# PSUM bank assignment in the selective-scan phase: two banks for the B broadcast, and the output projection sharing a bank with the input projection

A Trainium2 kernel in raw Bass, reviewed for correctness before it was run.

## The reference

~~~python
import numpy as np
import jax
import jax.numpy as jnp
def _softmax(x, axis=-1):
    return jax.nn.softmax(x, axis=axis)
def _gelu(x):
    return jax.nn.gelu(x, approximate=True)
def _silu(x):
    return jax.nn.silu(x)
def _sigmoid(x):
    return jax.nn.sigmoid(x)
def _layernorm(x, axis=-1, eps=1e-05):
    m = jnp.mean(x, axis=axis, keepdims=True)
    v = jnp.var(x, axis=axis, keepdims=True)
    return (x - m) / jnp.sqrt(v + eps)
def _scatter_add(tgt, idx, src, axis=0):
    return tgt.at[idx].add(src)
def _segment_sum(src, seg, n):
    return jax.ops.segment_sum(src, seg, n)
kernel_name = 'mk_recurrent_d1_jaxref_r8_fcbeb9'
def setup_inputs(seed: int=0):
    np.random.seed(seed)
    _w = jnp.asarray
    def _L0_attn_setup():
        import jax, jax.numpy as jnp
        import numpy as np
        import math
        D_MODEL = 128
        D_INNER = 256
        D_HALF = D_INNER // 2
        D_STATE = 16
        D_CONV = 4
        DT_RANK = 64
        B_SZ = 4
        L = 256
        def _dw_conv(x, w, b):
            y = jax.lax.conv_general_dilated(x, w, window_strides=(1,), padding='SAME', feature_group_count=x.shape[-1], dimension_numbers=('NWC', 'WIO', 'NWC'))
            return y + b
        def _selective_scan(u, delta, A, Bc, Cc, D):
            b, l, d = u.shape
            n = A.shape[1]
            def step(h, inp):
                d_t, u_t, B_t, C_t = inp
                dA = jnp.exp(d_t[..., None] * A)
                h = dA * h + (d_t * u_t)[..., None] * B_t[:, None, :]
                y = jnp.einsum('bdn,bn->bd', h, C_t)
                return (h, y)
            h0 = jnp.zeros((b, d, n), u.dtype)
            xs = (jnp.moveaxis(delta, 1, 0), jnp.moveaxis(u, 1, 0), jnp.moveaxis(Bc, 1, 0), jnp.moveaxis(Cc, 1, 0))
            _, ys = jax.lax.scan(step, h0, xs)
            return jnp.moveaxis(ys, 0, 1) + u * D
        key = jax.random.key(seed)
        ks = jax.random.split(key, 12)
        x = jax.random.normal(ks[0], (B_SZ, L, D_MODEL), jnp.float32)
        W_in = jax.random.normal(ks[1], (D_MODEL, D_INNER), jnp.float32) * D_MODEL ** (-0.5)
        conv_x_w = jax.random.normal(ks[2], (D_CONV, 1, D_HALF), jnp.float32) * D_CONV ** (-0.5)
        conv_x_b = jnp.zeros((D_HALF,), jnp.float32)
        conv_z_w = jax.random.normal(ks[3], (D_CONV, 1, D_HALF), jnp.float32) * D_CONV ** (-0.5)
        conv_z_b = jnp.zeros((D_HALF,), jnp.float32)
        W_xdbl = jax.random.normal(ks[4], (D_HALF, DT_RANK + 2 * D_STATE), jnp.float32) * D_HALF ** (-0.5)
        dt_init_std = DT_RANK ** (-0.5)
        W_dt = jax.random.uniform(ks[5], (DT_RANK, D_HALF), jnp.float32, -dt_init_std, dt_init_std)
        rand_vals = jax.random.uniform(ks[6], (D_HALF,))
        dt_bias = jnp.exp(rand_vals * (math.log(0.1) - math.log(0.001)) + math.log(0.001))
        dt_bias = jnp.clip(dt_bias, 0.0001)
        inv_dt = dt_bias + jnp.log(-jnp.expm1(-dt_bias))
        D = jnp.ones((D_HALF,), jnp.float32)
        W_out = jax.random.normal(ks[7], (D_INNER, D_MODEL), jnp.float32) * D_INNER ** (-0.5)
        b_out = jnp.zeros((D_MODEL,), jnp.float32)
        return dict(x=x, W_in=W_in, conv_x_w=conv_x_w, conv_x_b=conv_x_b, conv_z_w=conv_z_w, conv_z_b=conv_z_b, W_xdbl=W_xdbl, W_dt=W_dt, inv_dt=inv_dt, D=D, W_out=W_out, b_out=b_out)
    _L0_attn_in = _L0_attn_setup()
    def _L0_ffn_setup():
        import jax, jax.numpy as jnp
        import numpy as np
        DIM = 128
        DEPTH = 6
        HEADS = 16
        DIM_HEAD = 64
        WINDOW = 32
        INNER = HEADS * DIM_HEAD
        DIM_INNER = int(DIM * 4 * 2 / 3)
        QK_SCALE = 8.0
        def shift_tokens(t):
            a, s = jnp.split(t, 2, -1)
            s = jnp.pad(s, ((0, 0), (1, 0), (0, 0)))[:, :-1]
            return jnp.concatenate([a, s], -1)
        def l2norm(t):
            return t / jnp.maximum(jnp.linalg.norm(t, axis=-1, keepdims=True), 1e-12)
        def rotate_half(x):
            x1, x2 = jnp.split(x, 2, -1)
            return jnp.concatenate([-x2, x1], -1)
        def rotary_tables(n):
            half = jnp.arange(0, DIM_HEAD, 2, dtype=jnp.float32)
            inv_freq = 1.0 / 10000.0 ** (half / DIM_HEAD)
            t = jnp.arange(n, dtype=jnp.float32)
            freqs = t[:, None] * inv_freq[None, :]
            freqs = jnp.concatenate([freqs, freqs], -1)
            base_scale = (half + 0.4 * DIM_HEAD) / (1.4 * DIM_HEAD)
            power = (t - n // 2) / (WINDOW // 2)
            scale = base_scale[None, :] ** power[:, None]
            scale = jnp.concatenate([scale, scale], -1)
            return (freqs, scale)
        def local_attention(q, k, v):
            b, h, n, d = q.shape
            w = WINDOW
            nw = n // w
            bq = q.reshape(b, h, nw, w, d)
            bk = k.reshape(b, h, nw, w, d)
            bv = v.reshape(b, h, nw, w, d)
            def look(t):
                p = jnp.pad(t, ((0, 0), (0, 0), (1, 0), (0, 0), (0, 0)))
                return jnp.concatenate([p[:, :, :nw], p[:, :, 1:]], axis=3)
            bk2, bv2 = (look(bk), look(bv))
            seq = jnp.arange(n).reshape(nw, w)
            seq_p = jnp.pad(seq, ((1, 0), (0, 0)), constant_values=-1)
            jt = jnp.concatenate([seq_p[:nw], seq_p[1:]], axis=1)
            it = seq[:, :, None]
            jb = jt[:, None, :]
            mask = (it < jb) | (it > jb + w) | (jb == -1)
            sim = jnp.einsum('bhwie,bhwje->bhwij', bq, bk2) * QK_SCALE
            sim = jnp.where(mask, -jnp.finfo(sim.dtype).max, sim)
            attn = jax.nn.softmax(sim, -1)
            out = jnp.einsum('bhwij,bhwje->bhwie', attn, bv2)
            return out.reshape(b, h, n, d)
        def attn_layer(x, Wqkv, qs, ksc, Wo):
            b, n, _ = x.shape
            qkv = x @ Wqkv
            q, k, v = jnp.split(qkv, 3, -1)
            sh = lambda t: t.reshape(b, n, HEADS, DIM_HEAD).transpose(0, 2, 1, 3)
            q, k, v = (sh(q), sh(k), sh(v))
            q = l2norm(q) * qs
            k = l2norm(k) * ksc
            freqs, scale = rotary_tables(n)
            cos, sin = (jnp.cos(freqs), jnp.sin(freqs))
            q = q * cos * scale + rotate_half(q) * sin * scale
            inv = 1.0 / scale
            k = k * cos * inv + rotate_half(k) * sin * inv
            out = local_attention(q, k, v)
            out = out.transpose(0, 2, 1, 3).reshape(b, n, INNER)
            return out @ Wo
        def ffn_layer(x, g, bln, W1, b1, W2, b2):
            mu = x.mean(-1, keepdims=True)
            var = ((x - mu) ** 2).mean(-1, keepdims=True)
            xn = (x - mu) / jnp.sqrt(var + 1e-05) * g + bln
            hg = xn @ W1 + b1
            a, gate = jnp.split(hg, 2, -1)
            return a * jax.nn.gelu(gate, approximate=False) @ W2 + b2
        key = jax.random.key(seed)
        ks = jax.random.split(key, 8)
        B, N = (2, 256)
        init = lambda k, shape: jax.random.normal(k, shape, jnp.float32) * 0.02
        return {'x': jax.random.normal(ks[0], (B, N, DIM), jnp.float32), 'Wqkv': init(ks[1], (DEPTH, DIM, 3 * INNER)), 'q_scale': jnp.ones((DEPTH, DIM_HEAD), jnp.float32), 'k_scale': jnp.ones((DEPTH, DIM_HEAD), jnp.float32), 'Wo': init(ks[2], (DEPTH, INNER, DIM)), 'ln_g': jnp.ones((DEPTH, DIM), jnp.float32), 'ln_b': jnp.zeros((DEPTH, DIM), jnp.float32), 'W1': init(ks[3], (DEPTH, DIM, 2 * DIM_INNER)), 'b1': jnp.zeros((DEPTH, 2 * DIM_INNER), jnp.float32), 'W2': init(ks[4], (DEPTH, DIM_INNER, DIM)), 'b2': jnp.zeros((DEPTH, DIM), jnp.float32)}
    _L0_ffn_in = _L0_ffn_setup()
    _d = {'L0_attn_x': _L0_attn_in['x'], 'L0_attn_W_in': _L0_attn_in['W_in'], 'L0_attn_conv_x_w': _L0_attn_in['conv_x_w'], 'L0_attn_conv_x_b': _L0_attn_in['conv_x_b'], 'L0_attn_conv_z_w': _L0_attn_in['conv_z_w'], 'L0_attn_conv_z_b': _L0_attn_in['conv_z_b'], 'L0_attn_W_xdbl': _L0_attn_in['W_xdbl'], 'L0_attn_W_dt': _L0_attn_in['W_dt'], 'L0_attn_inv_dt': _L0_attn_in['inv_dt'], 'L0_attn_D': _L0_attn_in['D'], 'L0_attn_W_out': _L0_attn_in['W_out'], 'L0_attn_b_out': _L0_attn_in['b_out'], 'L0_ffn_Wqkv': _L0_ffn_in['Wqkv'], 'L0_ffn_q_scale': _L0_ffn_in['q_scale'], 'L0_ffn_k_scale': _L0_ffn_in['k_scale'], 'L0_ffn_Wo': _L0_ffn_in['Wo'], 'L0_ffn_ln_g': _L0_ffn_in['ln_g'], 'L0_ffn_ln_b': _L0_ffn_in['ln_b'], 'L0_ffn_W1': _L0_ffn_in['W1'], 'L0_ffn_b1': _L0_ffn_in['b1'], 'L0_ffn_W2': _L0_ffn_in['W2'], 'L0_ffn_b2': _L0_ffn_in['b2']}
    _x0 = _d['L0_attn_x']
    _d['L0_attn_x'] = jax.random.normal(jax.random.fold_in(jax.random.key(seed), 1), (16, 256, 128), dtype=_x0.dtype)
    del _x0
    return _d
def reference(L0_attn_x, L0_attn_W_in, L0_attn_conv_x_w, L0_attn_conv_x_b, L0_attn_conv_z_w, L0_attn_conv_z_b, L0_attn_W_xdbl, L0_attn_W_dt, L0_attn_inv_dt, L0_attn_D, L0_attn_W_out, L0_attn_b_out, L0_ffn_Wqkv, L0_ffn_q_scale, L0_ffn_k_scale, L0_ffn_Wo, L0_ffn_ln_g, L0_ffn_ln_b, L0_ffn_W1, L0_ffn_b1, L0_ffn_W2, L0_ffn_b2):
    def _L0_attn_ref(x, W_in, conv_x_w, conv_x_b, conv_z_w, conv_z_b, W_xdbl, W_dt, inv_dt, D, W_out, b_out):
        import jax, jax.numpy as jnp
        import numpy as np
        import math
        D_MODEL = 128
        D_INNER = 256
        D_HALF = D_INNER // 2
        D_STATE = 16
        D_CONV = 4
        DT_RANK = 64
        B_SZ = 4
        L = 256
        def _dw_conv(x, w, b):
            y = jax.lax.conv_general_dilated(x, w, window_strides=(1,), padding='SAME', feature_group_count=x.shape[-1], dimension_numbers=('NWC', 'WIO', 'NWC'))
            return y + b
        def _selective_scan(u, delta, A, Bc, Cc, D):
            b, l, d = u.shape
            n = A.shape[1]
            def step(h, inp):
                d_t, u_t, B_t, C_t = inp
                dA = jnp.exp(d_t[..., None] * A)
                h = dA * h + (d_t * u_t)[..., None] * B_t[:, None, :]
                y = jnp.einsum('bdn,bn->bd', h, C_t)
                return (h, y)
            h0 = jnp.zeros((b, d, n), u.dtype)
            xs = (jnp.moveaxis(delta, 1, 0), jnp.moveaxis(u, 1, 0), jnp.moveaxis(Bc, 1, 0), jnp.moveaxis(Cc, 1, 0))
            _, ys = jax.lax.scan(step, h0, xs)
            return jnp.moveaxis(ys, 0, 1) + u * D
        xz = x @ W_in
        xs, z = jnp.split(xz, 2, axis=-1)
        A = -jnp.tile(jnp.arange(1, D_STATE + 1, dtype=jnp.float32), (D_HALF, 1))
        xs = jax.nn.silu(_dw_conv(xs, conv_x_w, conv_x_b))
        z = jax.nn.silu(_dw_conv(z, conv_z_w, conv_z_b))
        x_dbl = xs @ W_xdbl
        dt_low, Bc, Cc = jnp.split(x_dbl, [DT_RANK, DT_RANK + D_STATE], axis=-1)
        dt = dt_low @ W_dt + inv_dt
        delta = jax.nn.softplus(dt + inv_dt)
        y = _selective_scan(xs, delta, A, Bc, Cc, D)
        y = jnp.concatenate([y, z], axis=-1)
        return y @ W_out + b_out
    def _L0_ffn_ref(x, Wqkv, q_scale, k_scale, Wo, ln_g, ln_b, W1, b1, W2, b2):
        import jax, jax.numpy as jnp
        import numpy as np
        DIM = 128
        DEPTH = 6
        HEADS = 16
        DIM_HEAD = 64
        WINDOW = 32
        INNER = HEADS * DIM_HEAD
        DIM_INNER = int(DIM * 4 * 2 / 3)
        QK_SCALE = 8.0
        def shift_tokens(t):
            a, s = jnp.split(t, 2, -1)
            s = jnp.pad(s, ((0, 0), (1, 0), (0, 0)))[:, :-1]
            return jnp.concatenate([a, s], -1)
        def l2norm(t):
            return t / jnp.maximum(jnp.linalg.norm(t, axis=-1, keepdims=True), 1e-12)
        def rotate_half(x):
            x1, x2 = jnp.split(x, 2, -1)
            return jnp.concatenate([-x2, x1], -1)
        def rotary_tables(n):
            half = jnp.arange(0, DIM_HEAD, 2, dtype=jnp.float32)
            inv_freq = 1.0 / 10000.0 ** (half / DIM_HEAD)
            t = jnp.arange(n, dtype=jnp.float32)
            freqs = t[:, None] * inv_freq[None, :]
            freqs = jnp.concatenate([freqs, freqs], -1)
            base_scale = (half + 0.4 * DIM_HEAD) / (1.4 * DIM_HEAD)
            power = (t - n // 2) / (WINDOW // 2)
            scale = base_scale[None, :] ** power[:, None]
            scale = jnp.concatenate([scale, scale], -1)
            return (freqs, scale)
        def local_attention(q, k, v):
            b, h, n, d = q.shape
            w = WINDOW
            nw = n // w
            bq = q.reshape(b, h, nw, w, d)
            bk = k.reshape(b, h, nw, w, d)
            bv = v.reshape(b, h, nw, w, d)
            def look(t):
                p = jnp.pad(t, ((0, 0), (0, 0), (1, 0), (0, 0), (0, 0)))
                return jnp.concatenate([p[:, :, :nw], p[:, :, 1:]], axis=3)
            bk2, bv2 = (look(bk), look(bv))
            seq = jnp.arange(n).reshape(nw, w)
            seq_p = jnp.pad(seq, ((1, 0), (0, 0)), constant_values=-1)
            jt = jnp.concatenate([seq_p[:nw], seq_p[1:]], axis=1)
            it = seq[:, :, None]
            jb = jt[:, None, :]
            mask = (it < jb) | (it > jb + w) | (jb == -1)
            sim = jnp.einsum('bhwie,bhwje->bhwij', bq, bk2) * QK_SCALE
            sim = jnp.where(mask, -jnp.finfo(sim.dtype).max, sim)
            attn = jax.nn.softmax(sim, -1)
            out = jnp.einsum('bhwij,bhwje->bhwie', attn, bv2)
            return out.reshape(b, h, n, d)
        def attn_layer(x, Wqkv, qs, ksc, Wo):
            b, n, _ = x.shape
            qkv = x @ Wqkv
            q, k, v = jnp.split(qkv, 3, -1)
            sh = lambda t: t.reshape(b, n, HEADS, DIM_HEAD).transpose(0, 2, 1, 3)
            q, k, v = (sh(q), sh(k), sh(v))
            q = l2norm(q) * qs
            k = l2norm(k) * ksc
            freqs, scale = rotary_tables(n)
            cos, sin = (jnp.cos(freqs), jnp.sin(freqs))
            q = q * cos * scale + rotate_half(q) * sin * scale
            inv = 1.0 / scale
            k = k * cos * inv + rotate_half(k) * sin * inv
            out = local_attention(q, k, v)
            out = out.transpose(0, 2, 1, 3).reshape(b, n, INNER)
            return out @ Wo
        def ffn_layer(x, g, bln, W1, b1, W2, b2):
            mu = x.mean(-1, keepdims=True)
            var = ((x - mu) ** 2).mean(-1, keepdims=True)
            xn = (x - mu) / jnp.sqrt(var + 1e-05) * g + bln
            hg = xn @ W1 + b1
            a, gate = jnp.split(hg, 2, -1)
            return a * jax.nn.gelu(gate, approximate=False) @ W2 + b2
        for i in range(DEPTH):
            x = attn_layer(shift_tokens(x), Wqkv[i], q_scale[i], k_scale[i], Wo[i]) + x
            x = ffn_layer(shift_tokens(x), ln_g[i], ln_b[i], W1[i], b1[i], W2[i], b2[i]) + x
        return x
    x = L0_attn_x
    xn = _layernorm(x, axis=-1)
    s = _L0_attn_ref(xn, L0_attn_W_in, L0_attn_conv_x_w, L0_attn_conv_x_b, L0_attn_conv_z_w, L0_attn_conv_z_b, L0_attn_W_xdbl, L0_attn_W_dt, L0_attn_inv_dt, L0_attn_D, L0_attn_W_out, L0_attn_b_out)
    g = _silu(_L0_ffn_ref(xn, L0_ffn_Wqkv, L0_ffn_q_scale, L0_ffn_k_scale, L0_ffn_Wo, L0_ffn_ln_g, L0_ffn_ln_b, L0_ffn_W1, L0_ffn_b1, L0_ffn_W2, L0_ffn_b2))
    x = x + s * g
    return x
_drawn_inputs = setup_inputs
def setup_inputs(seed=0):
    import zlib
    import numpy as np
    out = dict(_drawn_inputs(seed))
    spreads = {'L0_attn_conv_x_b': (0.0, 0.325),
     'L0_attn_conv_z_b': (0.0, 2.0),
     'L0_attn_D': (1.0, 0.6),
     'L0_attn_b_out': (0.0, 2.0),
     'L0_ffn_q_scale': (1.0, 0.6),
     'L0_ffn_k_scale': (1.0, 0.6),
     'L0_ffn_ln_g': (1.0, 0.6),
     'L0_ffn_ln_b': (0.0, 0.8),
     'L0_ffn_b1': (0.0, 0.8),
     'L0_ffn_b2': (0.0, 0.1)}
    factors = {'L0_attn_W_xdbl': 5.262,
     'L0_attn_W_dt': 8.0,
     'L0_attn_inv_dt': 7.51,
     'L0_ffn_W1': 5.052,
     'L0_ffn_W2': 4.97,
     'L0_attn_conv_z_w': 8.0}
    for name, (base, spread) in spreads.items():
        noise = np.random.default_rng([zlib.crc32(name.encode()), seed]).standard_normal(out[name].shape)
        drawn = base * np.exp(spread * noise) if base else spread * noise
        out[name] = jnp.asarray(drawn.astype(out[name].dtype))
    for name, factor in factors.items():
        out[name] = (out[name] * factor).astype(out[name].dtype)
    return out
~~~

## The kernel before

This version passed the check below.

Parts that the change does not touch are left out, as marked.

~~~python
from contextlib import ExitStack
import numpy as np
import concourse.bass as bass
from concourse import mybir
ALU = mybir.AluOpType
ACT = mybir.ActivationFunctionType
AX_X = mybir.AxisListType.X
F32 = mybir.dt.float32
F32R = mybir.dt.float32r
P = 128
BATCH, SEQ, DIM = 16, 256, 128
TOKENS = BATCH * SEQ
GB = 2
GT = GB * SEQ
GROUPS = TOKENS // GT
TILES = TOKENS // P
DEPTH, HEADS, DH, WINDOW = 6, 16, 64, 32
INNER = HEADS * DH
PAIRS = HEADS // 2
FF = int(DIM * 4 * 2 / 3)
FCH = [(0, 128), (128, 128), (256, FF - 256)]
D_STATE, DT_RANK, D_CONV = 16, 64, 4
QK_SCALE = 8.0
MASKED = -1e30
R_LOG2 = 24
NBLK = 2 * PAIRS
STEPS = PAIRS * GB
UW = 2 * P + WINDOW
V_QS, V_KS, V_G, V_B, V_B2, V_B1A, V_B1G, NVEC = 0, 1, 2, 3, 4, 5, 8, 11
M_CXW, M_CZW, M_CXB, M_CZB, M_DT2, M_D, M_BO, NMV = 0, 4, 8, 9, 10, 11, 12, 13
CREDIT = 1
NH = 4
VW = INNER // 4
QUADS = PAIRS // 2
KSLOT = 2
NSQ = 8
KUP = float(2 ** (R_LOG2 // 2))
ITEMS = DEPTH * GROUPS
CHUNKS = 8
WC = 512
W1C = FF
ROLES = ("prev2", "prev", "cur", "next")
BANK_STEPS = [[("prev2", "dn", 0, 4), ("next", "qk", 0, 5)],
# ... lines 44 to 58 left out
WO_STEP, NWO = 2, 4
V_STEPS = {1: ("cur", 4), 3: ("cur", 5), 5: ("cur", 6), 7: ("cur", 7),
           9: ("next", 0), 11: ("next", 1), 13: ("next", 2), 15: ("next", 3)}
QUAD_STEPS = {1: ("cur", 3), 5: ("next", 0), 8: ("next", 1), 13: ("next", 2)}
SPREAD_STEPS = {0: ("cur", 3), 4: ("cur", 4), 5: ("cur", 5), 7: ("cur", 6), 9: ("cur", 7),
                11: ("next", 0), 12: ("next", 1), 14: ("next", 2)}
SCALE_STEPS = {13: [("next", 0)], 15: [("next", 1)], 1: [("cur", 2)], 3: [("cur", 3)], 6: [("cur", 4)],
               8: [("cur", 5)], 10: [("cur", 6)], 12: [("cur", 7)]}
SCORE_TILES = [(0, 0, 0), (1, 32, 32), (2, P, P - WINDOW), (3, P + 64, P + 32)]
HALVES = np.arange(DH).reshape(2, DH // 2).T.reshape(-1)
BANK_USES = [use for step in BANK_STEPS for use in step]
BANK_OF = {use[1:3]: use[3] for use in BANK_USES}
def build(nc, x_in, W_in, W_xdbl, W_dt, W_out, mvec, Wqkv, Wo, W1, W2, lvec, tabs_c, mask_c, ident_c,
          headsum_c, statepick_c, out):
    ctx = ExitStack()
    with ctx:
        def sb(name, shape, dt=F32):
            return ctx.enter_context(nc.sbuf_tensor(name, shape, dt))
        def sem(name):
            return ctx.enter_context(nc.semaphore(name))
# ... lines 79 to 121 left out
        lvq = sb("lvq", [P, 2])
        mv = sb("mv", [P, NMV])
        st = rsum[:, 0:4 * TILES].rearrange("p (a t) -> p a t", t=TILES)
        eps = sb("eps", [P, 1])
        bank = [ctx.enter_context(nc.psum_tensor(f"bank{i}", [P, GT], F32)) for i in range(8)]
        k_dram = nc.dram_tensor("k_scratch", (2, 2, 4, GT), F32, kind="Internal").ap()
        s_dram = nc.dram_tensor("s_scratch", (P, TOKENS), F32, kind="Internal").ap()
# ... lines 129 to 134 left out
        statepick = vt_f[:, 0:32 * P].rearrange("p (n c) -> p n c", c=P)
        pick_B, pick_C = wqk_h, wqk_l
        xd_h = (rkb_r[0:96, 0, :], xn_h[0:96, :])
        xd_l = (rkb_r[0:96, 1, :], xn_l[0:96, :])
        w_in = ab[:, 0, 0, 0:2 * P]
        w_xdbl = ab[:, 0, 1, 0:DT_RANK + 2 * D_STATE]
        w_dt = ab[:, 1, 0, 0:P]
        w_out = ab[:, 1, 1, 0:2 * P]
        PADW = SEQ + D_CONV - 1
        pad_x = sm[:, 0, :, 0:PADW]
        pad_z = sm[:, 1, :, 0:PADW]
        ct = [rot[:, i, :] for i in range(4)]
        u, z_act, delta, du = ([rot[:, i, :], rot[:, i + 1, :]] for i in (4, 6, 9, 11))
        xd, yy = rot[:, 8, :], rot[:, 13, :]
        sp = [rot[:, 14 + i, :] for i in range(2)]
        hst = [wide[:, i, :] for i in range(NH)]
        hC = [wide[:, NH + i, :] for i in range(4)]
        s_out = gg[:, 2, :]
        dA = [sq[:, i, :] for i in range(4)]
        dBu = [sq[:, 4 + i, :] for i in range(4)]
        B_sb = [pr[:, i, :, 0:SEQ] for i in range(2)]
        C_sb = [gg[:, i, :] for i in range(2)]
        consts_in = sem("consts_in")
# ... lines 158 to 166 left out
        consts_made = sem("consts_made")
        m_proj, m_pad, m_conv, m_silu, m_xdbl, m_xd = (sem(f"m_{n}") for n in ("proj", "pad", "conv", "silu", "xdbl", "xd"))
        m_dt, m_soft, m_soft2, m_softl, m_delta, m_B, m_C = (
            sem(f"m_{n}") for n in ("dt", "soft", "soft2", "softl", "delta", "B", "C"))
        m_Bs, m_Cs, m_dA, m_dBu, m_scan, m_hC, m_acc, m_y, m_s, m_sout, m_sdma = (
            sem(f"m_{n}") for n in ("Bs", "Cs", "dA", "dBu", "scan", "hC", "acc", "y", "s", "sout", "sdma"))
        m_cv, m_rl, m_du = (sem(f"m_{n}") for n in ("cv", "rl", "du"))
# ... lines 174 to 196 left out
        NCONST = 11
# ... lines 198 to 246 left out
        def three_pass(eng, o, wh, wl, ah, al):
            eng.matmul(o, wh, ah, start=True, stop=False)
            eng.matmul(o, wl, ah, start=False, stop=False)
            return eng.matmul(o, wh, al, start=False, stop=True)
        def after(eng, what, g, per, k):
            if not isinstance(g, int):
# ... lines 253 to 255 left out
        def state_groups(eng, group):
            group(0, 0, True)
            with eng.Fori(0, (GROUPS - 2) // 2) as h:
                group(eng.snap(h * 2 + 1), 1, True)
                group(eng.snap(h * 2 + 2), 0, True)
            group(GROUPS - 1, 1, False)
        def settle(eng):
            eng.wait_ge(consts_made, 1)
        def seqs(ap):
            return ap.rearrange("p (b t) -> p b t", b=GB)
        def qk_chunk(t, a):
# ... lines 267 to 277 left out
        def _(sp_e):
            sp_e.dma_start(xtok, x_in.rearrange("b (t p) c -> p (b t) c", p=P)).then_inc(xtok_in, 16)
            for dst, src in ((ident[:, :], ident_c), (w_in, W_in), (mv[:, :], mvec),
                             (w_xdbl, W_xdbl), (w_dt[0:DT_RANK, :], W_dt),
                             (w_out[:, :].rearrange("p (t c) -> p t c", t=2), W_out.rearrange("(t p) c -> p t c", p=P)),
                             (statepick[0:96, :, :], statepick_c), (lv_all[:, :], lvec),
                             (tab[:, :, :], tabs_c), (mask[:, :], mask_c), (headsum[:, :, :], headsum_c)):
                sp_e.dma_start(dst, src).then_inc(consts_in, 16)
            with sp_e.Fori(0, GROUPS) as g:
                sp_e.wait_ge(m_sout, g + 1)
                sp_e.dma_start(s_dram[:, bass.ds(g * GT, GT)], s_out).then_inc(m_sdma, 16)
            sp_e.wait_ge(m_sdma, 16 * GROUPS)
            def load_chunk(layer, c):
# ... lines 291 to 316 left out
            def turn(n, o, par, gs, kind, l):
# ... lines 318 to 344 left out
                def shift(q):
                    added = held(sp_e, n.n[1] + (q + 1))
                    src = seqs(xT[:, bass.ds(gs[1] * GT, GT)])
                    sp_e.wait_ge(at_add, added)
                    sp_e.dma_start(seqs(xs)[0:64], src[0:64]).then_inc(xs_in, 16)
                    sp_e.dma_start(seqs(xs)[64:128, :, 1:SEQ], src[64:128, :, 0:SEQ - 1]).then_inc(xs_in, 16)
                for s in range(16):
                    if nxt is not None:
                        swap(s, nxt)
                    if s == 5 and prev is not None:
                        shift(prev)
                    if s == 3 and cur is not None:
                        keep_k_norms(1, cur)
                    if s == 10 and nxt is not None:
                        keep_k_norms(0, nxt)
                    if s in SPREAD_STEPS and group_of(SPREAD_STEPS[s][0], o) is not None:
                        spread_k_norm(SPREAD_STEPS[s][1], group_of(SPREAD_STEPS[s][0], o))
                    if kind == "load" and s in (8, 9):
                        load_chunk(nl, s - 8)
                    if kind == "T0" and s in (1, 3, 5, 9, 12, 14):
                        load_chunk(nl, 2 + (1, 3, 5, 9, 12, 14).index(s))
                    if kind == "T1" and s == 7:
                        sp_e.wait_ge(at_out, n.n[4])
                        load_wo(nl)
                    if kind == "T2" and s == 4:
                        sp_e.wait_ge(f_dn, n.n[1] - 1)
                        load_w2(nl)
            for c in range(CHUNKS):
                load_chunk(0, c)
            load_wo(0)
            load_w2(0)
            flow(sp_e, turn, (1, 2, 4, 8, 16), (64,))
            sp_e.wait_ge(f_add, ITEMS + CREDIT)
            sp_e.dma_start(xtok, x_in.rearrange("b (t p) c -> p (b t) c", p=P)).then_inc(s_in, 16)
            sp_e.dma_start(rotw[:, TOKENS:2 * TOKENS], s_dram[:, :]).then_inc(s_in, 16)
            ov = out.rearrange("b (t p) c -> p (b t) c", p=P)
            with sp_e.Fori(0, GROUPS) as g:
                sp_e.wait_ge(g_out, g + 1 + CREDIT)
                sp_e.dma_start(ov[:, bass.ds(g * 4, 4), :], xtok[:, bass.ds(g * 4, 4), :]).then_inc(out_dma, 16)
            sp_e.wait_ge(out_dma, 16 * GROUPS)
        @block.tensor
        def _(pe):
            pe.wait_ge(consts_in, 16 * NCONST)
            pe.wait_ge(ln0_xn, 1)
            for t in range(TILES):
                if t >= 16 and t % 4 == 0:
                    pe.wait_ge(ln0_xT, t // 4 - 3)
                mm = pe.transpose(bank[t // 4 % 4][:, t % 4 * P:t % 4 * P + P], xtok[:, t, :], ident[:, :])
                if t % 4 == 3:
                    mm.then_inc(ln0_tr, 1)
            pe.wait_ge(ln0_xT, GROUPS)
            def prelude(part, g, par):
                if part == "proj":
                    for i in range(2):
                        after(pe, m_pad, g, 2, i - 1)
                        pe.matmul(bank[i][:, :], w_in[:, i * P:i * P + P], xT[:, bass.ds(g * GT, GT)], start=True,
                                  stop=True).then_inc(m_proj, 1)
                if part == "xdbl":
                    after(pe, m_silu, g, 2, 1)
                    after(pe, m_xsplit, g, 1, 0)
                    pe.matmul(bank[2][0:96, :], w_xdbl, u[par], start=True, stop=True).then_inc(m_xdbl, 1)
                if part == "dt":
                    after(pe, m_xd, g, 1, 1)
                    after(pe, m_soft, g, 1, 0)
                    after(pe, m_rl, g, 1, 0)
                    pe.matmul(bank[3][:, :], w_dt[0:DT_RANK, :], xd[0:DT_RANK, :], start=True, stop=True)\
                        .then_inc(m_dt, 1)
            def add_state(n, g):
                after(pe, m_hC, g, D_STATE, n + 1)
                if n == 0:
                    after(pe, m_y, g, 1, 0)
                pe.matmul(bank[7][:, :], ident[:, :], hC[n % 4], start=(n == 0), stop=(n == D_STATE - 1)).then_inc(m_acc, 1)
            def state_out(g, par):
                after(pe, m_y, g, 1, 1)
                after(pe, m_sout, g, 1, 0)
                pe.matmul(bank[6][:, :], w_out[:, 0:P], yy, start=True, stop=False)
                pe.matmul(bank[6][:, :], w_out[:, P:2 * P], z_act[par], start=False, stop=True).then_inc(m_s, 1)
            def group(g, par, more):
                before = g - 1 if isinstance(g, int) else pe.snap(g - 1)
                following = g + 1 if isinstance(g, int) else pe.snap(g + 1)
                after(pe, m_xsplit, g, 1, 1)
                for n in range(D_STATE):
                    after(pe, m_Bs, g, D_STATE, n)
                    pe.matmul(bank[4][:, :], pick_B[0:96, n, :], xd_h[par], start=True, stop=False)
                    pe.matmul(bank[4][:, :], pick_B[0:96, n, :], xd_l[par], start=False, stop=True).then_inc(m_B, 1)
                    after(pe, m_Cs, g, D_STATE, n)
                    pe.matmul(bank[5][:, :], pick_C[0:96, n, :], xd_h[par], start=True, stop=False)
                    pe.matmul(bank[5][:, :], pick_C[0:96, n, :], xd_l[par], start=False, stop=True).then_inc(m_C, 1)
                    if n >= 3:
                        add_state(n - 3, g)
                    elif not isinstance(g, int) or g > 0:
                        add_state(n + 13, before)
                    if n == 4 and (not isinstance(g, int) or g > 0):
                        state_out(before, 1 - par)
                    if more and n in (1, 8, 11):
                        prelude({1: "proj", 8: "xdbl", 11: "dt"}[n], following, 1 - par)
            for part in ("proj", "xdbl", "dt"):
                prelude(part, 0, 0)
            state_groups(pe, group)
            for n in (13, 14, 15):
                add_state(n, GROUPS - 1)
            state_out(GROUPS - 1, 1)
            pe.wait_ge(consts_made, 1)
            pe.wait_ge(m_sout, GROUPS)
            def turn(n, o, par, gs, kind, l):
                prev2, prev, cur, nxt = o
                n1, n2, n3, n4, n8, n16 = (n.n[k] for k in (1, 2, 3, 4, 8, 16))
                chunk0 = pe.snap((l + 1) * CHUNKS) if kind in ("T0", "T1", "T2") else None
                def free_bank(k):
                    reader = {"qk": (qk_sq, n16, 16), "rqT": (rq_sb, n2, 2), "wo": (at_add, n1, 1), "cen": (f_xc, n1, 1),
                              "var": (f_ln, n1, 1), "g": (f_gcp, n3, 3), "a": (f_h, n3, 3), "dn": (f_add, n1, 1)}
                    before = dict(zip(ROLES, (-3 if prev2 is not None else None, prev2, prev, cur)))
                    for b in range(k - 1, k - 1 - len(BANK_USES), -1):
                        role, what, i, bk = BANK_USES[b]
                        q = group_of(role, o) if b >= 0 else before[role]
                        if bk == BANK_USES[k][3] and q is not None:
                            read, base, per = reader[what]
                            pe.wait_ge(read, base + (q * per + i + 1))
                            return
                def q_norms(h, q, bk):
                    norms = held(pe, n2 + (2 * q + h + 1))
                    settle(pe)
                    pe.wait_ge(r_exp, norms)
                    for t in range(4):
                        mm = pe.transpose(bk[:, t * P:t * P + P], rsum[:, t * P:t * P + P], ident[:, :])
                    mm.then_inc(rq_T, 1)
                def project(j, q, bk):
                    if j == 0:
                        pe.wait_ge(x_split, n1 + (q + 1))
                    if kind == "T0" and j in (0, 4, 8, 12):
                        pe.wait_ge(w_lo, chunk0 + (1, 3, 4, 5)[j // 4])
                    blk = PAIRS * (j % 2) + j // 2
                    three_pass(pe, bk[:, :], wqk_h[:, blk, :], wqk_l[:, blk, :],
                               xh[:, 1 - par, :, :].rearrange("p b t -> p (b t)"),
                               xl[:, 1 - par, :, :].rearrange("p b t -> p (b t)")).then_inc(qk_proj, 1)
                def make_v(s):
                    role, i = V_STEPS[s]
                    if kind == "T0" and i == 0:
                        pe.wait_ge(w_lo, chunk0 + 2)
# ... lines 484 to 496 left out
                def square_sums(k, q):
# ... lines 498 to 500 left out
                    for t in range(4):
                        mm = pe.matmul(bank[7][32 * t:32 * t + 32, :], headsum[:, k % 2, :],
                                       sq[:, (4 * k + t) % NSQ, :], start=(k % 2 == 0), stop=(k % 2 == 1),
                                       skip_group_check=True)
                    mm.then_inc(sq_part, 1)
                def scores(s):
# ... lines 507 to 514 left out
                    for half, c, k0 in SCORE_TILES:
                        part = slice(64 * (half % 2), 64 * (half % 2) + 64)
                        for i in range(2):
                            rows = slice(64 * i, 64 * i + 64)
                            mm = pe.matmul(bank[i][part, c:c + 96], rot[rows, p, c0 + 64 * half:c0 + 64 * half + 64],
                                           rot[rows, PAIRS + p, c0 + k0:c0 + k0 + 96], start=True, stop=True)
                    mm.then_inc(sc_ps, 1)
                def transpose_probs(e, q):
# ... lines 523 to 529 left out
                def outputs(s, p, q):
# ... lines 531 to 535 left out
                    for b in range(2):
                        e = 2 * p + b
                        c0 = b * SEQ
                        for t in range(2):
                            cols = slice(c0, c0 + P + WINDOW) if t == 0 else slice(c0 + P, c0 + SEQ)
                            for i in range(2):
                                ch = slice((2 * p + i) * DH, (2 * p + i) * DH + DH)
                                mm = pe.matmul(bank[3][64 * i:64 * i + 64, cols], vtok[:, 2 * b + t, ch],
                                               pt[:, e % 4, i, t, 0:cols.stop - cols.start],
                                               start=(b == 0 and t == 0), stop=True, skip_group_check=True)
                    mm.then_inc(o_ps, 1)
                def project_out(c, q):
# ... lines 548 to 554 left out
                def centre(q, bk):
                    pe.wait_ge(xs_in, n.z[32] + (32 * q + 32))
                    pe.matmul(bk[:, :], center_w[:, :], xs, start=True, stop=True).then_inc(f_cen, 1)
                def variance(q, bk):
                    pe.wait_ge(f_sq, n1 + (q + 1))
                    pe.matmul(bk[:, :], mean_w[:, :], xs, start=True, stop=True).then_inc(f_var, 1)
                def up(half, c, q, bk):
                    if half == 1 and c == 0:
# ... lines 563 to 619 left out
            with pe.Fori(0, GROUPS) as g:
                pe.wait_ge(g_mul, g + 1 + CREDIT)
                pe.wait_ge(g_out, g + CREDIT)
                for t in range(4):
                    mm = pe.transpose(bank[0][:, t * P:t * P + P], ab[:, 1, 0, t * P:t * P + P], ident[:, :])
                mm.then_inc(g_T, 1)
        @block.scalar
        def _(act):
            act.wait_ge(ln0_mean, 1)
            act.activation(xsq, xtok, ACT.Square).then_inc(ln0_sq, 1)
            act.wait_ge(ln0_var, 1)
            act.activation(st[:, 2, :], st[:, 1, :], ACT.Ln).then_inc(link["act"], 1)
            act.wait_ge(link["act"], 1)
            act.activation(st[:, 3, :], st[:, 2, :], ACT.Exp, scale=-0.5).then_inc(ln0_rstd, 1)
            act.wait_ge(consts_in, 16 * NCONST)
            act.wait_ge(consts_made, 1)
            def prelude(part, g, par):
                if part == "pads":
                    for i, pad in enumerate((pad_x, pad_z)):
                        after(act, m_proj, g, 2, i + 1)
                        after(act, m_conv, g, 2, i - 1)
                        act.activation(pad[:, :, 1:1 + SEQ], seqs(bank[i][:, :]), ACT.Copy).then_inc(m_pad, 1)
                if part == "silu":
                    after(act, m_y, g, 1, -1)
                    after(act, m_s, g, 1, -1)
                    for i, o in enumerate((u[par], z_act[par])):
                        after(act, m_conv, g, 2, i + 1)
                        act.activation(o, ct[i], ACT.Silu).then_inc(m_silu, 1)
                    act.preload_act_table_set("natural_log_exp_and_others")
                if part == "xd":
                    after(act, m_xdbl, g, 1, 1)
                    after(act, m_dt, g, 1, 0)
                    act.activation(xd[0:96, :], bank[2][0:96, :], ACT.Copy).then_inc(m_xd, 1)
                    act.activation(xd_h[par], bank[2][0:96, :], ACT.Copy).then_inc(m_xh, 1)
                if part == "soft":
                    after(act, m_dt, g, 1, 1)
                    after(act, m_delta, g, 1, 0)
                    act.activation(sp[0], bank[3][:, :], ACT.Abs, bias=mv[:, M_DT2:M_DT2 + 1]).then_inc(m_soft, 1)
                    after(act, m_soft, g, 1, 1)
                    act.activation(sp[1], sp[0], ACT.Exp, scale=-1.0).then_inc(m_soft2, 1)
                    after(act, m_soft2, g, 1, 1)
                    act.activation(sp[0], sp[1], ACT.Ln, bias=1.0).then_inc(m_softl, 1)
            def state_out(g):
                after(act, m_s, g, 1, 1)
                after(act, m_sdma, g, 16, 0)
                act.activation(s_out, bank[6][:, :], ACT.Identity, bias=mv[:, M_BO:M_BO + 1]).then_inc(m_sout, 1)
            def group(g, par, more):
                before = g - 1 if isinstance(g, int) else act.snap(g - 1)
                following = g + 1 if isinstance(g, int) else act.snap(g + 1)
                after(act, m_delta, g, 1, 1)
                for n in range(D_STATE):
                    after(act, m_B, g, D_STATE, n + 1)
                    after(act, m_dBu, g, D_STATE, n - 1)
                    act.activation(B_sb[n % 2], seqs(bank[4][:, :]), ACT.Copy).then_inc(m_Bs, 1)
                    after(act, m_scan, g, D_STATE, n - 3)
                    act.activation(seqs(dA[n % 4])[:, :, 1:SEQ], seqs(delta[par])[:, :, 1:SEQ], ACT.Exp,
                                   scale=-float(n + 1)).then_inc(m_dA, 1)
                    after(act, m_C, g, D_STATE, n + 1)
                    after(act, m_hC, g, D_STATE, n - 1)
                    act.activation(C_sb[n % 2], bank[5][:, :], ACT.Copy).then_inc(m_Cs, 1)
                    if n == 5 and (not isinstance(g, int) or g > 0):
                        state_out(before)
                    if more and n in (2, 7, 9, 12):
                        prelude({2: "pads", 7: "silu", 9: "xd", 12: "soft"}[n], following, 1 - par)
            for part in ("pads", "silu", "xd", "soft"):
                prelude(part, 0, 0)
            state_groups(act, group)
            state_out(GROUPS - 1)
            def split_high(layer, c):
                total = 112 if c % 2 == 0 else 80
                due = {0: 32, 2: 64, 4: 96, 6: 112, 1: 16, 3: 48, 5: 64, 7: 80}[c]
                landed = held(act, total * layer + due if isinstance(layer, int) else act.snap(layer * total + due))
                settle(act)
                act.wait_ge(raw_in[c % 2], landed)
                src, hi, _ = chunk_views(c)
                act.activation(hi, src, ACT.Copy).then_inc(w_hi, 1)
            def turn(n, o, par, gs, kind, l):
                prev2, prev, cur, nxt = o
                n1, n2, n3, n4, n8, n16 = (n.n[k] for k in (1, 2, 3, 4, 8, 16))
                nl = act.snap(l + 1) if kind in ("T0", "T2") else None
                def square(j, q):
                    act.wait_ge(qk_mul, n16 + (16 * q + j + 1))
                    if j % 4 == 0 and (cur is not None or j >= 8):
                        act.wait_ge(sq_part, n4 + (4 * q + j // 4 - 1))
                    act.activation(sq[:, j % NSQ, :], use_bank("qk", j)[:, :], ACT.Square).then_inc(qk_sq, 1)
                def probabilities(s):
                    p, b = s // 2, s % 2
                    act.wait_ge(sc_bias, n16 + (s + 1))
                    if s >= 4 or prev is not None:
                        act.wait_ge(p_T, n16 + (s - 3))
                        act.wait_ge(p_Tsb, n16 + (s - 3))
                    for i in range(2):
                        for t in range(2):
                            cs = slice(0, P) if t == 0 else slice(P, UW)
                            ins = act.activation(pr[:, s % 4, i, cs], sm[:, s % 2, i, cs], ACT.Exp,
                                                 bias=nb[:, s, t, i:i + 1], scale=head_scale(rq, p, b)[:, t, i:i + 1],
                                                 accum_out=den[:, s, t, i:i + 1])
                    ins.then_inc(p_exp, 1)
                def copy_outputs(p, q):
                    act.wait_ge(o_ps, n8 + (8 * q + p + 1))
                    if q == cur and prev is not None:
                        act.wait_ge(at_out, n4 + (4 * (q - 1) + p // 2 + 1))
                    act.activation(wide[:, p, :], bank[3][:, :], ACT.Copy).then_inc(o_sb, 1)
                def copy_v(i, q):
                    c, b = i // 2, i % 2
                    act.wait_ge(v_proj, n8 + (8 * q + i + 1))
                    act.activation(vtok[:, 2 * b:2 * b + 2, c * VW:c * VW + VW],
                                   bank[3][:, :].rearrange("p (t c) -> p t c", t=2), ACT.Copy).then_inc(v_sb, 1)
                def norms(h, q, ln):
                    if q is not None:
                        act.wait_ge(sq_clamp, n2 + (2 * q + h + 1))
                        act.activation(rsum[:, :], rsum[:, :], ACT.Ln, scale=float(2 ** R_LOG2)).then_inc(r_ln, 1)
                    if ln is not None:
                        act.wait_ge(f_var, n1 + (ln + 1))
                        act.activation(xs, use_bank("var", 0)[:, :], ACT.Ln, bias=eps[:, 0:1]).then_inc(f_ln, 1)
                    if q is not None:
                        act.wait_ge(r_ln, n2 + (2 * q + h + 1))
# ... lines 737 to 740 left out
                def gate(c, q):
                    cn = FCH[c][1]
                    act.wait_ge(f_g, n3 + (3 * q + c + 1))
                    act.activation(gg[0:cn, c, :], use_bank("g", c)[0:cn, :], ACT.Identity,
                                   bias=lv[0:cn, V_B1G + c:V_B1G + c + 1]).then_inc(f_gcp, 1)
                def gelu(q):
                    for c in range(3):
# ... lines 748 to 756 left out
                for s in range(16):
# ... lines 758 to 767 left out
                    if s == 7 and prev is not None:
                        act.wait_ge(f_cen, n1 + (prev + 1))
                        act.activation(xs, use_bank("cen", 0)[:, :], ACT.Square).then_inc(f_sq, 1)
                        act.activation(xn, use_bank("cen", 0)[:, :], ACT.Copy).then_inc(f_xc, 1)
                    if s == 9 and (nxt is not None or prev is not None):
                        norms(0, nxt, prev)
# ... lines 774 to 785 left out
                    if s == 10 and prev is not None:
                        act.wait_ge(f_gb, n1 + (prev + 1))
                        act.activation(xn_h[:, :], xn, ACT.Copy).then_inc(f_hi, 1)
            act.preload_act_table_set("natural_log_exp_and_others")
            for c in range(CHUNKS):
                if c == 0:
                    act.wait_ge(m_sout, GROUPS)
                split_high(0, c)
            flow(act, turn, (1, 2, 3, 4, 8, 16))
# ... lines 795 to 799 left out
        def _(pool):
            for i, c in enumerate(credited):
                pool.memset(credit[:, i:i + 1], 0.0).then_inc(c, CREDIT)
            def weigh(n, g, par):
                after(pool, m_scan, g, D_STATE, n + 1)
                after(pool, m_Cs, g, D_STATE, n + 1)
                after(pool, m_acc, g, D_STATE, n - 3)
                pool.tensor_tensor(hC[n % 4], hst[n % NH], C_sb[n % 2], ALU.mult).then_inc(m_hC, 1)
            def group(g, par, more):
                before = g - 1 if isinstance(g, int) else pool.snap(g - 1)
                after(pool, m_du, g, 1, 1)
                for n in range(D_STATE):
                    after(pool, m_Bs, g, D_STATE, n + 1)
                    after(pool, m_scan, g, D_STATE, n - 3)
                    pool.tensor_tensor(seqs(dBu[n % 4]), seqs(du[par]), B_sb[n % 2], ALU.mult).then_inc(m_dBu, 1)
                    if n >= 1:
                        weigh(n - 1, g, par)
                    elif not isinstance(g, int) or g > 0:
                        weigh(D_STATE - 1, before, 1 - par)
            state_groups(pool, group)
            weigh(D_STATE - 1, GROUPS - 1, 1)
            def turn(n, o, par, gs, kind, l):
                prev2, prev, cur, nxt = o
# ... lines 823 to 880 left out
        def _(dve):
# ... lines 882 to 907 left out
            dve.tensor_scalar(center_w[:, :], ident[:, :], 1.0 / DIM, None, ALU.subtract)
            dve.tensor_copy(pick_B[0:96, :, :], statepick[0:96, 0:D_STATE, :])
            dve.tensor_copy(pick_C[0:96, :, :], statepick[0:96, D_STATE:2 * D_STATE, :])
            dve.tensor_scalar(mv[:, M_DT2:M_DT2 + 1], mv[:, M_DT2:M_DT2 + 1], 2.0, None, ALU.mult).then_inc(consts_made, 1)
            dve.wait_ge(consts_made, 1)
            dve.wait_ge(ln0_xT, GROUPS)
            for i in range(4):
                dve.memset(seqs(dA[i])[:, :, 0:1], 0.0)
            def prelude(part, g, par):
                if part[:4] == "conv":
                    i, k0 = int(part[4]), int(part[5])
                    pad, w0, b0 = ((pad_x, M_CXW, M_CXB), (pad_z, M_CZW, M_CZB))[i]
                    if k0 == 0:
                        after(dve, m_pad, g, 2, i + 1)
                        dve.tensor_scalar(seqs(ct[2 + i]), pad[:, :, 0:SEQ], mv[:, w0:w0 + 1], mv[:, b0:b0 + 1],
                                          ALU.mult, ALU.add).then_inc(m_cv, 1)
                        after(dve, m_silu, g, 2, i - 1)
                    for k in (1,) if k0 == 0 else (2, 3):
                        src, dst = (ct[2 + i], ct[i]) if k % 2 else (ct[i], ct[2 + i])
                        after(dve, m_cv, g, 6, i * 3 + k)
                        ins = dve.scalar_tensor_tensor(seqs(dst), pad[:, :, k:k + SEQ], mv[:, w0 + k:w0 + k + 1],
                                                       seqs(src), ALU.mult, ALU.add)
                        ins.then_inc(m_cv if k < D_CONV - 1 else m_conv, 1)
                if part == "xlow":
                    after(dve, m_xh, g, 1, 1)
                    dve.tensor_tensor(xd_l[par], bank[2][0:96, :], xd_h[par].bitcast(F32), ALU.subtract)\
                        .then_inc(m_xsplit, 1)
                if part == "relu":
                    after(dve, m_dt, g, 1, 1)
                    after(dve, m_soft, g, 1, 1)
                    dve.tensor_scalar(delta[par], bank[3][:, :], mv[:, M_DT2:M_DT2 + 1], 0.0, ALU.add, ALU.max)\
                        .then_inc(m_rl, 1)
                if part == "delta":
# ... lines 941 to 945 left out
            def skip(g, par):
                after(dve, m_acc, g, D_STATE, D_STATE)
                after(dve, m_s, g, 1, 0)
                dve.scalar_tensor_tensor(yy, u[par], mv[:, M_D:M_D + 1], bank[7][:, :], ALU.mult, ALU.add).then_inc(m_y, 1)
            PARTS = {3: ("conv00",), 4: ("conv02",), 5: ("conv10",), 6: ("conv12",), 10: ("xlow",), 12: ("relu",),
                     14: ("delta",)}
            def group(g, par, more):
                before = g - 1 if isinstance(g, int) else dve.snap(g - 1)
                following = g + 1 if isinstance(g, int) else dve.snap(g + 1)
                for n in range(D_STATE):
                    after(dve, m_dA, g, D_STATE, n + 1)
                    after(dve, m_dBu, g, D_STATE, n + 1)
                    after(dve, m_hC, g, D_STATE, n - 3)
                    dve.tensor_tensor_scan(hst[n % NH], dA[n % 4], dBu[n % 4], 0.0,
                                           ALU.mult, ALU.add).then_inc(m_scan, 1)
                    if n == 2 and (not isinstance(g, int) or g > 0):
                        skip(before, 1 - par)
                    if more:
                        for part in PARTS.get(n, ()):
                            prelude(part, following, 1 - par)
# ... lines 966 to 969 left out
            skip(GROUPS - 1, 1)
            dve.wait_ge(m_sout, GROUPS)
            def split_low(layer, c):
                made = held(dve, layer * CHUNKS + c + 1 if isinstance(layer, int) else dve.snap(layer * CHUNKS + (c + 1)))
# ... lines 974 to 988 left out
            def split_high_x(g, buf):
                src = seqs(xT[:, bass.ds(g * GT, GT)])
                dve.tensor_copy(xh[0:64, buf, :, :], src[0:64])
                dve.tensor_copy(xh[64:128, buf, :, 1:SEQ], src[64:128, :, 0:SEQ - 1]).then_inc(x_hi, 1)
            def split_low_x(g, buf, count, half):
                src = seqs(xT[:, bass.ds(g * GT, GT)])
                if half == 0:
                    dve.wait_ge(x_hi, count)
# ... lines 997 to 1000 left out
            def turn(n, o, par, gs, kind, l):
# ... lines 1002 to 1005 left out
                def products(j, q):
# ... lines 1007 to 1009 left out
                    for i in range(2):
                        ins = dve.tensor_tensor(seqs(ab[:, j % 2, i, :]), seqs(use_bank("qk", j)[:, :]),
                                                ltab[:, 2 * (j % 2) + i:2 * (j % 2) + i + 1, :]
                                                .to_broadcast([P, GB, SEQ]), ALU.mult)
# ... lines 1014 to 1140 left out
def constants():
# ... lines 1142 to 1148 left out
    f = np.tile(freqs, (1, 4)).T
    s = np.tile(scale, (1, 4)).T
# ... lines 1151 to 1177 left out
def kernel(**inputs):
# ... lines 1179 to 1181 left out
    A, F = "L0_attn_", "L0_ffn_"
# ... lines 1183 to 1186 left out
    for l in range(DEPTH):
        qs, ks, b1 = i[F + "q_scale"][l][HALVES], i[F + "k_scale"][l][HALVES], i[F + "b1"][l]
        lay.append(columns(np.tile(qs, 2), np.tile(ks, 2),
# ... lines 1190 to 1197 left out
    aps = {n: nc.dram_tensor(n, a.shape, mybir.dt.from_np(a.dtype), kind="ExternalInput").ap()
           for n, a in arrays.items()}
    out = nc.dram_tensor("out", (BATCH, SEQ, DIM), F32, kind="ExternalOutput").ap()
# ... lines 1201 to 1204 left out
~~~

## The change

The change lets TensorE run one state further ahead of ScalarE when it broadcasts the rows of B. The product now alternates between `bank[4]` and `bank[6]`, and the matching wait on `m_Bs` is relaxed by one. To free `bank[6]`, the scan's output projection moves to `bank[0]`, which the input projection of the following group also uses. New waits on `m_pad` and `m_sout` make the two users of `bank[0]` take turns.

~~~diff
--- before.py
+++ after.py
@@ -396,8 +396,10 @@
             def prelude(part, g, par):
                 if part == "proj":
                     for i in range(2):
                         after(pe, m_pad, g, 2, i - 1)
+                        if i == 0:
+                            after(pe, m_sout, g, 1, -1)
                         pe.matmul(bank[i][:, :], w_in[:, i * P:i * P + P], xT[:, bass.ds(g * GT, GT)], start=True,
                                   stop=True).then_inc(m_proj, 1)
                 if part == "xdbl":
                     after(pe, m_silu, g, 2, 1)
@@ -415,27 +417,28 @@
                     after(pe, m_y, g, 1, 0)
                 pe.matmul(bank[7][:, :], ident[:, :], hC[n % 4], start=(n == 0), stop=(n == D_STATE - 1)).then_inc(m_acc, 1)
             def state_out(g, par):
                 after(pe, m_y, g, 1, 1)
-                after(pe, m_sout, g, 1, 0)
-                pe.matmul(bank[6][:, :], w_out[:, 0:P], yy, start=True, stop=False)
-                pe.matmul(bank[6][:, :], w_out[:, P:2 * P], z_act[par], start=False, stop=True).then_inc(m_s, 1)
+                pe.matmul(bank[0][:, :], w_out[:, 0:P], yy, start=True, stop=False)
+                pe.matmul(bank[0][:, :], w_out[:, P:2 * P], z_act[par], start=False, stop=True).then_inc(m_s, 1)
             def group(g, par, more):
                 before = g - 1 if isinstance(g, int) else pe.snap(g - 1)
                 following = g + 1 if isinstance(g, int) else pe.snap(g + 1)
                 after(pe, m_xsplit, g, 1, 1)
                 for n in range(D_STATE):
-                    after(pe, m_Bs, g, D_STATE, n)
-                    pe.matmul(bank[4][:, :], pick_B[0:96, n, :], xd_h[par], start=True, stop=False)
-                    pe.matmul(bank[4][:, :], pick_B[0:96, n, :], xd_l[par], start=False, stop=True).then_inc(m_B, 1)
+                    after(pe, m_Bs, g, D_STATE, n - 1)
+                    pe.matmul(bank[4 + n % 2 * 2][:, :], pick_B[0:96, n, :], xd_h[par], start=True, stop=False)
+                    pe.matmul(bank[4 + n % 2 * 2][:, :], pick_B[0:96, n, :], xd_l[par], start=False, stop=True).then_inc(m_B, 1)
                     after(pe, m_Cs, g, D_STATE, n)
                     pe.matmul(bank[5][:, :], pick_C[0:96, n, :], xd_h[par], start=True, stop=False)
                     pe.matmul(bank[5][:, :], pick_C[0:96, n, :], xd_l[par], start=False, stop=True).then_inc(m_C, 1)
                     if n >= 3:
                         add_state(n - 3, g)
                     elif not isinstance(g, int) or g > 0:
                         add_state(n + 13, before)
                     if n == 4 and (not isinstance(g, int) or g > 0):
+                        if more:
+                            after(pe, m_pad, g, 2, 3)
                         state_out(before, 1 - par)
                     if more and n in (1, 8, 11):
                         prelude({1: "proj", 8: "xdbl", 11: "dt"}[n], following, 1 - par)
             for part in ("proj", "xdbl", "dt"):
@@ -661,17 +664,17 @@
                     act.activation(sp[0], sp[1], ACT.Ln, bias=1.0).then_inc(m_softl, 1)
             def state_out(g):
                 after(act, m_s, g, 1, 1)
                 after(act, m_sdma, g, 16, 0)
-                act.activation(s_out, bank[6][:, :], ACT.Identity, bias=mv[:, M_BO:M_BO + 1]).then_inc(m_sout, 1)
+                act.activation(s_out, bank[0][:, :], ACT.Identity, bias=mv[:, M_BO:M_BO + 1]).then_inc(m_sout, 1)
             def group(g, par, more):
                 before = g - 1 if isinstance(g, int) else act.snap(g - 1)
                 following = g + 1 if isinstance(g, int) else act.snap(g + 1)
                 after(act, m_delta, g, 1, 1)
                 for n in range(D_STATE):
                     after(act, m_B, g, D_STATE, n + 1)
                     after(act, m_dBu, g, D_STATE, n - 1)
-                    act.activation(B_sb[n % 2], seqs(bank[4][:, :]), ACT.Copy).then_inc(m_Bs, 1)
+                    act.activation(B_sb[n % 2], seqs(bank[4 + n % 2 * 2][:, :]), ACT.Copy).then_inc(m_Bs, 1)
                     after(act, m_scan, g, D_STATE, n - 3)
                     act.activation(seqs(dA[n % 4])[:, :, 1:SEQ], seqs(delta[par])[:, :, 1:SEQ], ACT.Exp,
                                    scale=-float(n + 1)).then_inc(m_dA, 1)
                     after(act, m_C, g, D_STATE, n + 1)
~~~

## The check

The check is the build for the chip, then a run in the instruction-level simulator with its race detector on. The run must end, and the outputs must be finite and agree with the reference within bounds. The ways it can end:

A. it passes
B. a data race: two accesses to the same memory (SBUF, PSUM or DRAM) that nothing orders, a PSUM bank conflict among them
C. a semaphore race: a wait that different increments can meet, or an increment or clear that is not ordered with a wait and can change what the wait sees
D. deadlock or hang: instructions wait on each other for ever, whether the build finds the cycle, the simulator stops, or the run times out
E. NaN or inf turns up in an output or on the way
F. wrong values: finite, but they differ from the reference by more than the check allows
G. a read of memory that was never written or still holds another tile's data, or an access out of bounds
H. the build refuses the kernel: no space, an operand or instruction that the hardware rules do not allow, or a check of the builder such as low-precision accumulation
I. the chip stops the program with an error

## The review, before the run

**Meaning of `after`.** Its body is left out, but its uses fix it as a wait for `what >= g * per + k`. In `proj`, `after(pe, m_pad, g, 2, i - 1)` must mean the pads of group g-1, at counts 2g-1 and 2g. ScalarE's `after(act, m_s, g, 1, 1)` must mean the (g+1)-th output projection. A non-positive target is skipped for an integer g.

**B banks 4 and 6.** State n writes `bank[4 + n % 2 * 2]` after `m_Bs >= 16g + n - 1`, which is the copy of state n-2 from the same bank. At n = 0 and n = 1 the targets are 16g-1 and 16g, the copies of states 14 and 15 of the group before. Sixteen is even, so the parity carries over between groups. ScalarE reads the same index after `m_B >= 16g + n + 1`. Safe. In group 0 the first two waits vanish, and nothing earlier in the shown code uses banks 4 or 6.

**Weaker ordering through `m_Bs`.** `after(pe, m_Cs, g, D_STATE, n)` still precedes each C product. ScalarE copies B before C, so nothing else loses its order by more than one B product. Safe.

**Bank 0, projection then output.** `state_out(before)` runs at n = 4 of group G after `m_pad >= 2G + 3`. The prologue gives 2 pads, and `pads` for group G+1 raises the count to 2G+3 with its x half, which is the read of `bank[0]`. ScalarE does this at n = 2 and needs only `m_proj` and older convolutions. Right count, no cycle.

In the last group there is no `proj`. TensorE's waits on `m_Cs` already put it past ScalarE's older reads. Dropping `after(pe, m_sout, g, 1, 0)` from `state_out` is covered the same way.

**Bank 0, output then projection.** This place deserves the least trust. The added line is `after(pe, m_sout, g, 1, -1)` inside `proj`, where g is `following`, so in group G it waits for `m_sout >= G`.

`m_sout` rises only in ScalarE's `state_out`, at n = 5 of groups 1, 2, and so on, and once more after the last group. When TensorE reaches n = 1 of group G, the output projections already issued are those of groups 0 to G-2, so `m_sout` can be at most G-1. The G-th comes from `state_out(before, 1 - par)` at n = 4 of this same group, behind the wait in TensorE's own stream.

With numbers:
- `proj` for group 0 has target -1 and for group 1 has target 0, so both are skipped.
- In the first loop trip G = 1 and `following` = 2, so the wait is `m_sout >= 1` while `m_sout` is 0.
- Raising it needs ScalarE to see `m_s >= 1`, which needs TensorE's n = 4 products.
- ScalarE stops earlier still. At n = 2 it waits for `m_B >= 19`, but TensorE has issued only 18 B products (16 + 2).
- VectorE then lacks `m_dA` 19, GpSimd lacks `m_Bs` 19, and the sync queue waits for `m_sout >= 1`.

No other engine can release TensorE. `m_sout` seems to have no starting credit, because `sp_e.wait_ge(m_sout, g + 1)` adds no `CREDIT` where credited semaphores do.

The offset matches the one in ScalarE's `silu`, `after(act, m_s, g, 1, -1)`. That one is sound because it runs at n = 7, after the n = 4 output projection. At n = 1 the last available output projection is one older, so the offset would have to be -2.

**Races before that point.** In group 0 and at n = 0, 1 of group 1, `bank[0]` is used only by `proj` and its pad copy, ordered by `m_proj` and `m_pad`. No concurrent access to one bank appears. The Trainium skill's PSUM page makes the bank and quadrant the unit of conflict, and every handover here passes through a semaphore.

**Shapes, numerics, build.** All products that the change touches keep [P, GT] fp32 outputs, one full bank each, with unchanged operands and start/stop flags. No new tensor or semaphore is allocated.

Chances: A 3%, B 2%, C 1%, D 92%, E 0.5%, F 0.5%, G 0.5%, H 0.4%, I 0.1%.

Forecast: D

## The result

The version deadlocked.

~~~text
DeadlockException: Deadlock detected!
simulate(): machine quiescent with 5 timeline(s) still parked — deadlock:
  core 0 I-10703: parked on SemWait { wait: SyncWait { sync_type: semaphore, id: 123, ant_name: Some("m_B"), wait_mode: sem_ge_reg, wait_value: None, wait_reg: Some("Activation_tmp_10700") }, receive_overhead_ns: 4 }
  core 0 I-15157: parked on SemWait { wait: SyncWait { sync_type: semaphore, id: 125, ant_name: Some("m_Bs"), wait_mode: sem_ge_reg, wait_value: None, wait_reg: Some("Pool_tmp_15153") }, receive_overhead_ns: 8 }
  core 0 I-18668: parked on SemWait { wait: SyncWait { sync_type: semaphore, id: 127, ant_name: Some("m_dA"), wait_mode: sem_ge_reg, wait_value: None, wait_reg: Some("DVE_tmp_18665") }, receive_overhead_ns: 11 }
  core 0 I-24357: parked on SemWait { wait: SyncWait { sync_type: semaphore, id: 134, ant_name: Some("m_sout"), wait_mode: sem_ge_reg, wait_value: None, wait_reg: Some("SP_tmp_69") }, receive_overhead_ns: 0 }
  core 0 I-24429: parked on SemWait { wait: SyncWait { sync_type: semaphore, id: 134, ant_name: Some("m_sout"), wait_mode: sem_ge_reg, wait_value: None, wait_reg: Some("PE_tmp_2168") }, receive_overhead_ns: 12 }
  Core 0: ACT waits for PE, PE waits for ACT.
  The program has branches, so an instruction said to be still to come may never run.
  Core 0: ACT is stuck at I-10703 (EventSemaphore, just before kernel.py:676): m_B (Sem123) is 18 and must be >= 19. PE I-2176 (Matmult, kernel.py:430) adds 1 on each pass of its loop, and PE is stuck in that loop at I-24429; 47 more instructions would add to it.
  Core 0: PE is stuck at I-24429 (FusedRegOps, just before kernel.py:402): m_sout (Sem134) is 0 and must be >= 1. ACT I-10758 (Activation, kernel.py:668) would add 1, but comes 30 instructions after I-10703, where ACT is stuck; 3 more instructions would add to it.
  Core 0: DVE is stuck at I-18668 (EventSemaphore, just before kernel.py:962): m_dA (Sem127) is 18 and must be >= 19. ACT I-10684 (Activation, kernel.py:678) adds 1 on each pass of its loop, and ACT is stuck in that loop at I-10703; 47 more instructions would add to it.
  Core 0: PL is stuck at I-15157 (RegisterAlu, just before kernel.py:817): m_Bs (Sem125) is 18 and must be >= 19. ACT I-10680 (Activation, kernel.py:676) adds 1 on each pass of its loop, and ACT is stuck in that loop at I-10703; 47 more instructions would add to it.
[cut]
~~~

## The repair

A later version passed the same check. Against the failing version:

~~~diff
--- before.py
+++ after.py
@@ -392,19 +392,19 @@
                 mm = pe.transpose(bank[t // 4 % 4][:, t % 4 * P:t % 4 * P + P], xtok[:, t, :], ident[:, :])
                 if t % 4 == 3:
                     mm.then_inc(ln0_tr, 1)
             pe.wait_ge(ln0_xT, GROUPS)
             def prelude(part, g, par):
                 if part == "proj":
                     for i in range(2):
                         after(pe, m_pad, g, 2, i - 1)
                         if i == 0:
-                            after(pe, m_sout, g, 1, -1)
+                            after(pe, m_sout, g, 1, -2)
                         pe.matmul(bank[i][:, :], w_in[:, i * P:i * P + P], xT[:, bass.ds(g * GT, GT)], start=True,
                                   stop=True).then_inc(m_proj, 1)
                 if part == "xdbl":
                     after(pe, m_silu, g, 2, 1)
                     after(pe, m_xsplit, g, 1, 0)
                     pe.matmul(bank[2][0:96, :], w_xdbl, u[par], start=True, stop=True).then_inc(m_xdbl, 1)
                 if part == "dt":
                     after(pe, m_xd, g, 1, 1)
                     after(pe, m_soft, g, 1, 0)
~~~

## Why

**The fault.** The cause is one new line in TensorE's `proj` part:

`after(pe, m_sout, g, 1, -1)`

The group passed in is `following`. In group G the line therefore waits for `m_sout >= (G + 1) - 1 = G`. At that point in the program `m_sout` can reach only G-1.

**Code order on TensorE, group G.**
- At n = 1 come the B and C products, then `add_state(n + 13, before)`, then `proj` for group G+1 with the new wait.
- At n = 2 comes the next B product, which increments `m_B`.
- At n = 4 comes `state_out(before, 1 - par)`, whose second product increments `m_s`.

**Code order on ScalarE, group G.**
- At n = 2 it waits `after(act, m_B, g, D_STATE, n + 1)` before it copies B.
- At n = 5 it runs `state_out(before)`, which waits for `m_s` and then increments `m_sout`.

The G-th `m_sout` thus comes from ScalarE at n = 5 of group G. That needs TensorE's products from n = 2 onward and its output projection at n = 4. All of these stand behind TensorE's wait at n = 1, so TensorE waits for ScalarE and ScalarE waits for TensorE.

**The numbers.**
- The `proj` targets for groups 0 and 1 are -1 and 0, so neither blocks.
- In group 1, `following` is 2 and the target is 1. The message agrees: "m_sout (Sem134) is 0 and must be >= 1".
- TensorE has by then issued 16 B products in group 0 and two in group 1, which makes 18. ScalarE at n = 2 needs 16 + 2 + 1 = 19: "m_B (Sem123) is 18 and must be >= 19".
- VectorE lacks `m_dA` 19 and GpSimd lacks `m_Bs` 19, both from ScalarE's third state. The sync queue waits for `m_sout >= 1` to store the first result. These three are consequences and hold nobody in the cycle.

**The repair.** The only changed line turns -1 into -2, so the target in group G becomes G-1. In group 1 it is 0. For G >= 2 the required increment came at ScalarE's n = 5 of group G-1, after TensorE's n = 4 of that group. Both precede TensorE's n = 1 of group G in what they depend on, so the cycle is gone.

It is also the correct order and does not merely silence the check. When `proj` at n = 1 of group G overwrites `bank[0]`, the last output projection written there is that of group G-2. Its read is the (G-1)-th `m_sout`. The output of group G-1 is written there only later, at n = 4.

The alternation between `bank[4]` and `bank[6]`, the relaxed `m_Bs` target, the `m_pad` wait and the move of the output projection to `bank[0]` all stay in the passing version. The new wait was added because of that move, but none of these is part of the cycle.

**What is not settled.** By reading, the C product at n = 1 already waits for `m_Cs >= 16 * G + 1`. That puts ScalarE past the `state_out` that it runs at n = 5 of group G-1, so the repaired wait may add no ordering at all. Dropping it was not run.

## On a chip

The fault should hang a chip as well, because the wait cannot be met at any instruction speed: its increment depends on work later in TensorE's own stream. This rests on the code, and on the Trainium skill's page "Debugging Trainium Hangs", which lists an unsatisfiable set of semaphore waits among the causes of a hang. No run on a chip is shown.

## The review in hindsight

The review forecast D and named the line, the cycle and the counts. The deciding step was to translate the group index before judging the offset: "g is `following`, so in group G it waits for `m_sout >= G`". It then counted what could have been issued by n = 1: "`m_sout` can be at most G-1".

The first blocking trip it worked out, group 1 with `m_sout` 0 against 1 and `m_B` 18 against 19, matches the tool's message. So do the three engines it listed as held up behind.

Two further steps supported the verdict. It looked for a starting credit on `m_sout` and found that `sp_e.wait_ge(m_sout, g + 1)` adds none. It also compared the offset with `after(act, m_s, g, 1, -1)` in `silu`, and saw that the same -1 is sound there because that call stands at n = 7, after the n = 4 projection. From this it derived -2, which is the repair.

The other new handovers were closed with counts or, for the last group and the dropped `m_sout` wait, with TensorE's waits on `m_Cs`, and they remain in the version that passed.

## What to carry to other kernels

When a wait is added to a software-pipelined loop, rewrite its target in terms of the current trip, then list the increments that can happen without anything that comes after the wait in the waiter's own stream. If the needed increment depends on something later in the waiter's own stream, the loop deadlocks. An offset copied from another call has to be checked again against the place of the new call in the loop: here -1 on `m_s` works at ScalarE's n = 7, while for `m_sout` at TensorE's n = 1, ahead of the n = 4 projection, the largest offset that can be met is -2.
